# A change to a kernel

A Trainium2 kernel in raw Bass. Each change is traced through the code before it is run; then its result is given, and at the end why.

## The inputs

From the reference program:

~~~python
kernel_name = 'mk_decoder_postln_d2_seqx_r4_793a3d'
~~~

The reference program's inputs, by name, type and shape:

~~~text
x: float32 [16, 100, 256]
ctx_1024: float32 [16, 361, 256]
mask_BxS2_bf1: bool [16, 361]
L0_attn_Wq: float32 [256, 1024]
L0_attn_bq: float32 [1024]
L0_attn_Wk: float32 [256, 256]
L0_attn_bk: float32 [256]
L0_attn_Wv: float32 [256, 1024]
L0_attn_bv: float32 [1024]
L0_attn_sink_scalars: float32 [64, 1, 1]
L0_attn_v_nulls: float32 [64, 16]
L0_attn_Wo: float32 [256, 256]
L0_attn_bo: float32 [256]
L0_xattn_Wq: float32 [256, 256]
L0_xattn_bq: float32 [256]
L0_xattn_Wk: float32 [256, 256]
L0_xattn_bk: float32 [256]
L0_xattn_Wv: float32 [256, 256]
L0_xattn_bv: float32 [256]
L0_xattn_Wo: float32 [256, 256]
L0_xattn_bo: float32 [256]
L0_ffn_base_W: float32 [256, 256]
L0_ffn_base_b: float32 [256]
L0_ffn_disc_mu: float32 [8, 256]
L0_ffn_disc_sigma: float32 [8, 256]
L0_ffn_down_W: float32 [8, 256, 64]
L0_ffn_down_b: float32 [8, 64]
L0_ffn_up_W: float32 [8, 64, 256]
L0_ffn_up_b: float32 [8, 256]
L0_ffn_conv_W: float32 [8, 256, 256]
L0_ffn_conv_b: float32 [8, 256]
L1_attn_Wq: float32 [256, 256]
L1_attn_bq: float32 [256]
L1_attn_Wv: float32 [256, 256]
L1_attn_bv: float32 [256]
L1_attn_hyperplanes: float32 [17, 6]
L1_xattn_g_x: float32 [256]
L1_xattn_b_x: float32 [256]
L1_xattn_g_l: float32 [256]
L1_xattn_b_l: float32 [256]
L1_xattn_Wq: float32 [256, 1024]
L1_xattn_Wkv: float32 [256, 2048]
L1_xattn_Wout: float32 [1024, 256]
L1_xattn_g_o: float32 [256]
L1_xattn_b_o: float32 [256]
L1_ffn_Wr: float32 [256, 8]
L1_ffn_br: float32 [8]
L1_ffn_W1: float32 [8, 256, 1024]
L1_ffn_W2: float32 [8, 1024, 256]
~~~

## The kernel

This version passes the check below. Parts that the changes do not touch are left out, as marked.

~~~python
from contextlib import ExitStack
import concourse.bass as bass
import numpy as np
from concourse import mybir
F32 = mybir.dt.float32
U32 = mybir.dt.uint32
U8 = mybir.dt.uint8
BF16 = mybir.dt.bfloat16
ALU = mybir.AluOpType
ACT = mybir.ActivationFunctionType
AX = mybir.AxisListType.X
P = 128
NB, T, D = 16, 100, 256
# ... lines 14 to 18 left out
SC = 361
EPS = 1e-5
BIG = 1e30
class Chain:
# ... lines 23 to 26 left out
    def after(self, ins):
        ins.then_inc(self.sem, 1)
# ... lines 29 to 43 left out
    def sb(self, name, shape, dt=F32):
        return self.ctx.enter_context(self.nc.sbuf_tensor(f"{self.name}_{name}", shape, dt))
# ... lines 46 to 55 left out
class Side:
# ... lines 57 to 62 left out
    def steps(self, i, m):
        first, last = isinstance(i, int) and i == 0, isinstance(i, int) and i == NB - 1
        keep = [s for s in self.all if not (first and s[0] == "b") and not (last and s[0] == "f")]
        if first:
            base = len(self.fronts)
        else:
            base = 2 * len(self.fronts) + (i - 1) * len(self.all)
        return [(s, base + keep.index(s)) for s in self.slots[m] if s in keep]
# ... lines 71 to 88 left out
def above(eng, sem, n):
    if not isinstance(n, int) or n > 0:
        eng.wait_ge(sem, n)
# ... lines 92 to 108 left out
def self_attention(nc, X, ident, d):
# ... lines 110 to 112 left out
    with st:
        sb, ps, sem = st.sb, st.ps, st.sem
# ... lines 115 to 117 left out
        bk, bo = sb("bk", [T, D]), sb("bo", [T, D])
# ... lines 119 to 145 left out
        pS = ps("pS", [P, 4, 512])
# ... lines 147 to 168 left out
        with nc.Block() as block:
            @block.sync
            def _(sp):
                for dst, src in ((wk[:], rows(d["L0_attn_Wk"])), (wq[:], rows(d["L0_attn_Wq"])),
                                 (wv[:], rows(d["L0_attn_Wv"])), (wo[:], rows(d["L0_attn_Wo"])),
                                 (bk[:], bcast(d["L0_attn_bk"], T)), (bq[:], bcast(d["L0_attn_bq"], T)),
                                 (bv[:], bcast(d["L0_attn_bv"], T)), (bo[:], bcast(d["L0_attn_bo"], T)),
# ... lines 176 to 181 left out
            def _(pe):
                def x_turned(f):
                    pe.wait_ge(s_xs, f + 1)
                    above(pe, s_kT, f)
                    for k in range(KD):
                        last = nc.tensor.transpose(pk[:, k * T:(k + 1) * T], xs[:, k * P:(k + 1) * P],
                                                   ident[0:T, 0:T])
# ... lines 189 to 202 left out
                def k_turned(f):
                    pe.wait_ge(s_kr, f + 1)
                    for k in range(KD):
                        last = nc.tensor.transpose(pk[:, k * T:(k + 1) * T], kr[:, k * P:(k + 1) * P],
                                                   ident[0:T, 0:T])
                    last.then_inc(s_kTp, 1)
                def q_turned(f):
                    pe.wait_ge(s_qr, f + 1)
                    pe.wait_ge(s_qn, f + 1)
                    for k in range(KD):
                        for r in range(NBR):
                            last = nc.tensor.transpose(pq[:, k, r * T:(r + 1) * T],
                                                       qr[:, r * D + k * P:r * D + (k + 1) * P], ident[0:T, 0:T])
# ... lines 216 to 223 left out
                def scores(s, m):
# ... lines 225 to 229 left out
                    for e in range(2):
                        last = nc.tensor.matmul(pS[0:T, 2 * (m % 2) + e, 0:NBR * T], kTm[:, g, h + e, :],
                                                qT[:, g, :, :], start=True, stop=True)
                    last.then_inc(s_S, 1)
                def values(v, par, c):
                    g = c // 2
                    if c % 2 == 0:
                        pe.wait_ge(s_G, v * 2 + (g + 1))
                    if c == 0:
                        pe.wait_ge(s_v, v + 1)
                        above(pe, s_yr, v)
                    else:
                        pe.wait_ge(s_oN, v * 4 + c)
                    for rr in range(2):
                        r = 2 * (c % 2) + rr
                        for m in range(2):
                            for j in range(4):
                                hh = 4 * m + j
                                last = nc.tensor.matmul(
                                    pb[32 * j:32 * j + 32, (2 * rr + m) * T:(2 * rr + m + 1) * T],
                                    va[:, par, r * NH + g * HG + hh, :], L[:, par, g, hh, r, :],
                                    start=True, stop=True)
                    last.then_inc(s_av, 1)
                def values_turned(v, c):
                    pe.wait_ge(s_avT, v * 4 + (c + 1))
                    for q in range(4):
                        last = nc.tensor.transpose(pb[0:T, q * P:(q + 1) * P], avT[:, q, :], ident[:, :])
                    last.then_inc(s_oNp, 1)
                def context_turned(o):
                    pe.wait_ge(s_nm, o * 2 + 2)
                    pe.wait_ge(s_oN, o * 4 + 4)
                    for k in range(KD):
                        last = nc.tensor.transpose(pb[:, k * T:(k + 1) * T], cx[:, k * P:(k + 1) * P],
                                                   ident[0:T, 0:T])
# ... lines 264 to 270 left out
                def body(o, par):
# ... lines 272 to 286 left out
                    if V:
                        values(v, vp, 0)
# ... lines 289 to 296 left out
                    if V:
                        values(v, vp, 1)
# ... lines 299 to 304 left out
                    if V:
                        values(v, vp, 2)
# ... lines 307 to 314 left out
                    if V:
                        values(v, vp, 3)
# ... lines 317 to 325 left out
            def _(dv):
# ... lines 327 to 333 left out
                def k_roped(f):
# ... lines 335 to 342 left out
                    A = [ka[:, n].rearrange("p (h c) -> p h c", h=NH) for n in range(4)]
                    for n, (x, y_) in enumerate(((0, c), (1, s), (0, s), (1, c))):
                        ins = nc.vector.tensor_tensor(A[n], h[:, :, :, x], y_, ALU.mult)
                    ck.after(ins)
# ... lines 347 to 372 left out
                def masked(s, par, m, o):
# ... lines 374 to 379 left out
                    two = pS[0:T, 2 * (m % 2):2 * (m % 2) + 2, 0:NBR * T].rearrange("p e (r t) -> p e r t", r=NBR)
# ... lines 381 to 483 left out
            def _(ac):
                def k_factors(f):
# ... lines 486 to 489 left out
                    nc.scalar.activation(kf[:], kf[:], ACT.Exp, scale=-0.5).then_inc(s_a1, 1)
# ... lines 491 to 496 left out
                def exponential(s, par, m):
# ... lines 498 to 500 left out
                    ins = nc.scalar.activation(w, w, ACT.Exp)
                    if m % 4 == 3:
                        ins.then_inc(s_a2, 1)
# ... lines 504 to 523 left out
                def rstd(o):
# ... lines 525 to 528 left out
                    nc.scalar.activation(rs[:, 1:2], rs[:, 0:1], ACT.Exp, scale=-0.5).then_inc(s_rs, 1)
# ... lines 530 to 580 left out
            def _(po):
# ... lines 582 to 584 left out
                def q_roped(f):
# ... lines 586 to 591 left out
                    A = qa[:, :].rearrange("p (h c) -> p h c", c=DH // 2)
# ... lines 593 to 604 left out
                def residual(o):
                    above(po, s_yr, o)
                    nc.gpsimd.tensor_tensor(xb[:], X[0:T, o, :], bo[:], ALU.add).then_inc(s_xb, 1)
# ... lines 608 to 616 left out
def turned(nc, st, names, d, ident):
# ... lines 618 to 621 left out
    with bank, nc.Block() as block:
        pt = bank.ps("turn", [P, 512])
# ... lines 624 to 628 left out
        def _(pe):
            pe.wait_ge(s_l, 16 * len(names))
            for w, t in enumerate(nat):
                above(pe, s_r, w)
                for k in range(KD):
                    for o in range(KD):
                        last = nc.tensor.transpose(pt[:, k * D + o * P:k * D + (o + 1) * P],
                                                   t[:, o, k * P:(k + 1) * P], ident[:, :])
# ... lines 637 to 641 left out
                nc.scalar.copy(r[:, :, :].rearrange("p k n -> p (k n)"), pt[:, :]).then_inc(s_r, 1)
            ac.wait_ge(s_r, len(names))
    return res
def cross_attention(nc, X, ident, d):
    NC, KP_ = 3, 3 * P
    MP = NH // 2
    MQ = MP // 2
    QR = 32
    NT = P // QR
# ... lines 651 to 658 stand in the diff
        wqT, wkT, wvT, woT = turned(nc, st, ["L0_xattn_Wq", "L0_xattn_Wk", "L0_xattn_Wv", "L0_xattn_Wo"], d, ident)
        bq, bk = sb("bq", [P, KD]), sb("bk", [P, KD])
        bv, bo = sb("bv", [P, D]), sb("bo", [T, D])
        odd = sb("odd", [P, 2])
        qb = sb("qb", [P, KD, T])
        xs, xT = sb("xs", [T, D]), sb("xT", [P, KD, T])
        cn = sb("cn", [P, NC, D])
        cT = sb("cT", [P, KD, SC])
        kT = [sb(f"kT{b}", [P, KD, SC]) for b in range(2)]
# ... lines 668 to 674 stand in the diff
        o, oT = sb("o", [T, D]), sb("oT", [P, KD, T])
        xb, y = [sb(f"xb{b}", [T, D]) for b in range(2)], sb("y", [T, D])
        stats, mv, rs, eps = sb("stats", [T, 6]), sb("mv", [T, 2]), sb("rs", [T, 2]), sb("eps", [T, 1])
        gap = sb("gap", [T, 1])
        pS = ps("pS", [P, 4, 512])
        pPT = ps("pPT", [P, 2, 512])
        pav = ps("pav", [P, 512])
        pf = ps("side", [P, 512])
# ... lines 683 to 687 left out
        s_PTp, s_PT, s_AV = sem("probsT_in_psum"), sem("probsT_ready"), sem("values_summed")
# ... lines 689 to 692 left out
        side = Side(SLOTS, s_F, s_R)
        NW = 5
        with nc.Block() as block:
            @block.sync
            def _(sp):
                for dst, src in ((bq[:], d["L0_xattn_bq"].rearrange("(k p) -> p k", p=P)),
                                 (bk[:], d["L0_xattn_bk"].rearrange("(k p) -> p k", p=P)),
                                 (bv[:], bcast(d["L0_xattn_bv"], P)), (bo[:], bcast(d["L0_xattn_bo"], T)),
                                 (odd[:], d["c_odd"])):
                    with nc.allow_non_contiguous_dma("a bias by partition"):
                        sp.dma_start(dst, src).then_inc(s_w, 16)
                def load(i):
                    if not isinstance(i, int) or i:
                        sp.wait_ge(s_R, side.read_of(i - 1, "fc1"))
                    sp.dma_start(cn[:, 0:2, :], d["ctx_1024"][i, 0:2 * P, :].rearrange("(c p) n -> p c n", p=P))\
                        .then_inc(s_cn, 16)
                    sp.dma_start(cn[0:keys[2], 2, :], d["ctx_1024"][i, 2 * P:SC, :]).then_inc(s_cn, 16)
# ... lines 710 to 714 left out
            def _(pe):
                def step(name, n, i, b):
                    if name == "fx":
                        pe.wait_ge(s_xs, i + 1)
                    if name == "fc0":
                        pe.wait_ge(s_cn, 32 * i + 32)
                    above(pe, s_R, n)
                    if name == "fx":
                        for k in range(KD):
                            last = nc.tensor.transpose(pf[:, k * T:(k + 1) * T], xs[:, k * P:(k + 1) * P],
                                                       ident[0:T, 0:T])
                    elif name in ("fc0", "fc1"):
                        k = int(name[-1])
                        for c in range(NC):
                            last = nc.tensor.transpose(pf[:, c * P:c * P + keys[c]],
                                                       cn[0:keys[c], c, k * P:(k + 1) * P],
                                                       ident[0:keys[c], 0:keys[c]])
                    elif name in ("fk0", "fk1"):
                        e = int(name[-1])
                        for k in range(KD):
                            last = nc.tensor.matmul(pf[:, 0:SC], wkT[:, k, e * P:(e + 1) * P], cT[:, k, :],
                                                    start=k == 0, stop=k == KD - 1)
                    elif name == "fq":
# ... lines 738 to 741 left out
                    elif name in ("fv0", "fv1"):
                        for c in ((0, 1) if name == "fv0" else (2,)):
# ... lines 744 to 747 left out
                    elif name == "bo":
                        pe.wait_ge(s_av, i + 1)
                        for q in range(4):
                            last = nc.tensor.transpose(pf[0:T, q * P:(q + 1) * P], avT[:, q, :], ident[:, :])
                    elif name == "bp":
                        for k in range(KD):
                            last = nc.tensor.transpose(pf[:, k * T:(k + 1) * T], o[:, k * P:(k + 1) * P],
                                                       ident[0:T, 0:T])
                    elif name == "by":
# ... lines 757 to 760 left out
                def scores(i, b, m):
# ... lines 762 to 767 left out
                    for e, h in enumerate(pair(m)):
                        t = h % HG // 2
                        rows_ = slice(QR * t, QR * (t + 1))
                        last = nc.tensor.matmul(pS[0:T, 2 * (m % 2) + e, 0:SC], qTm[b][rows_, h // HG, h % 2, :],
                                                kT[b][rows_, h // HG, :], start=True, stop=True)
                    last.then_inc(s_S, 1)
                def turn(n, m):
                    pe.wait_ge(s_P, n + 1)
                    above(pe, s_PT, n)
# ... lines 777 to 783 stand in the diff
                    if m == 1:
                        pe.wait_ge(s_R, side.front_done(i))
                        above(pe, s_av, i)
                    four = [(k, e, h) for k in (m - 1, m) for e, h in enumerate(pair(k))]
                    for c in range(NC):
                        for k, e, h in four:
                            j = h // 2 % 4
                            last = nc.tensor.matmul(pav[32 * j:32 * j + 32, (m // 2) * T:(m // 2 + 1) * T],
# ... lines 792 to 818 stand in the diff
                for name, n in side.prologue():
# ... lines 820 to 833 stand in the diff
                    if name == "fq":
                        dv.wait_ge(s_F, n + 1)
                        above(dv, s_qm, i)
                        nc.vector.tensor_tensor(qb[:], pf[:, 0:KD * T].rearrange("p (k t) -> p k t", k=KD),
                                                bq[:, :].unsqueeze(2).broadcast_to([P, KD, T]), ALU.add)\
                            .then_inc(s_R, 1)
                    elif name in ("fv0", "fv1"):
                        dv.wait_ge(s_F, n + 1)
                        for c in ((0, 1) if name == "fv0" else (2,)):
                            ins = nc.vector.tensor_tensor(
# ... lines 844 to 846 left out
                        ins.then_inc(s_R, 1)
                    elif name == "bo":
# ... lines 849 to 851 left out
                        dv.wait_ge(s_dv, SET + 2 * i + 1)
                        for q in range(2):
                            ins = nc.vector.tensor_tensor(
# ... lines 855 to 858 left out
                        ins.then_inc(s_R, 1)
                    elif name == "by":
# ... lines 861 to 865 left out
                        dv.wait_ge(s_dv, SET + 2 * i + 2)
# ... lines 867 to 871 left out
                        .then_inc(s_x, 1)
                def maxima(i, m):
                    n = i * MP + m
                    dv.wait_ge(s_S, n + 1)
                    above(dv, s_P, n - 1)
                    nc.vector.reduce_max(nm[m % 2][:], pS[0:T, 2 * (m % 2):2 * (m % 2) + 2, 0:SC], AX, negate=True)\
                        .then_inc(s_mx, 1)
                def evac(n, quad, m):
                    dv.wait_ge(s_PTp, n + 1)
# ... lines 881 to 896 stand in the diff
                ch.after(nc.vector.tensor_scalar(odd[:], odd[:], SCALE, None, ALU.mult))
                for b in range(2):
# ... lines 899 to 904 stand in the diff
                nc.vector.memset(rc[:], 0.0).then_inc(s_z, 1)
                dv.wait_ge(s_z, 1)
# ... lines 907 to 912 stand in the diff
            @block.scalar
            def _(ac):
                def step(name, n, i, b):
                    if name in ("fx", "bp"):
                        ac.wait_ge(s_F, n + 1)
                        dst = xT if name == "fx" else oT
                        nc.scalar.copy(dst[:, :, :].rearrange("p k t -> p (k t)"), pf[:, 0:KD * T]).then_inc(s_R, 1)
                    elif name in ("fc0", "fc1"):
                        ac.wait_ge(s_F, n + 1)
                        nc.scalar.copy(cT[:, int(name[-1]), :], pf[:, 0:SC]).then_inc(s_R, 1)
                    elif name in ("fk0", "fk1"):
                        e = int(name[-1])
                        ac.wait_ge(s_F, n + 1)
                        nc.scalar.activation(kT[b][:, e, :], pf[:, 0:SC], ACT.Identity, bias=bk[:, e:e + 1])\
                            .then_inc(s_R, 1)
                def rstd(i):
                    ac.wait_ge(s_mv, i + 1)
                    nc.scalar.activation(rs[:, 0:1], mv[:, 1:2], ACT.Ln, bias=eps[:, 0:1]).then_inc(s_ln, 1)
                    ac.wait_ge(s_ln, i + 1)
                    nc.scalar.activation(rs[:, 1:2], rs[:, 0:1], ACT.Exp, scale=-0.5).then_inc(s_rs, 1)
# ... lines 933 to 941 stand in the diff
                    ac.wait_ge(s_PTp, n + 1)
                    above(ac, s_AV, quad - 1)
                    nc.scalar.copy(pT[m % 4][:], pPT[:, :, 0:NC * T]).then_inc(s_PT, 1)
                def sums(i):
# ... lines 946 to 965 stand in the diff
                for name, n in side.prologue():
                    step(name, n, 0, 0)
                over_batches(ac, body)
                evac(NB * MP - 1, NB * MQ - 1, MP - 1)
                sums(NB - 1)
                for name, n in side.epilogue():
                    step(name, n, NB - 1, 1)
                rstd(NB - 1)
            @block.gpsimd
            def _(po):
                def stage(i):
                    if not isinstance(i, int) or i:
                        po.wait_ge(s_R, side.read_of(i - 1, "fx"))
                    nc.gpsimd.tensor_copy(xs[:], X[0:T, i, :]).then_inc(s_xs, 1)
                def residual(i, b):
                    nc.gpsimd.tensor_tensor(xb[b][:], X[0:T, i, :], bo[:], ALU.add).then_inc(s_xb, 1)
                def q_masked(i, b):
                    po.wait_ge(s_R, side.read_of(i, "fq"))
                    if not isinstance(i, int) or i > 1:
                        po.wait_ge(s_S, (i - 1) * MP)
                    for e in range(KD):
                        ins = nc.gpsimd.tensor_tensor(
                            qTm[b][:, e, :, :], qb[:, e, :].unsqueeze(1).broadcast_to([P, 2, T]),
                            odd[:, :].unsqueeze(2).broadcast_to([P, 2, T]), ALU.mult)
                    ins.then_inc(s_qm, 1)
# ... lines 991 to 1008 left out
def expert_adapter(nc, X, ident, d):
    E, R = 8, 64
    st = Stage(nc, "ea")
    with st:
        sb, ps, sem = st.sb, st.ps, st.sem
# ... lines 1014 to 1047 left out
        with nc.Block() as block:
# ... lines 1049 to 1068 left out
            def _(pe):
                pe.wait_ge(s_rt, 16 * 3)
                for part, src in ((0, X), (1, xsq)):
                    if part:
                        pe.wait_ge(s_sq, 1)
                    for b in range(NB):
                        last = nc.tensor.matmul(pm[0:NB, part * D:(part + 1) * D], sel[:, b, :], src[0:T, b, :],
# ... lines 1076 to 1078 left out
                for j in range(3):
                    for k in range(KD):
                        last = nc.tensor.transpose(pl[:, (j * KD + k) * E:(j * KD + k + 1) * E],
                                                   tab[:, j, k * P:(k + 1) * P], ident[0:E, 0:E])
                last.then_inc(s_tabT, 1)
                pe.wait_ge(s_mr, 1)
                for k in range(2 * KD):
                    last = nc.tensor.transpose(pm[:, k * NB:(k + 1) * NB], mom[:, k * P:(k + 1) * P],
                                               ident[0:NB, 0:NB])
# ... lines 1088 to 1099 left out
                for w in range(E + 1):
                    above(pe, s_tr, w - 1)
                    src = wb if w == E else wc[:, w]
                    for k in range(KD):
                        for o in range(KD):
                            last = nc.tensor.transpose(pt[w % 2][:, k * D + o * P:k * D + (o + 1) * P],
                                                       src[:, o, k * P:(k + 1) * P], ident[:, :])
# ... lines 1107 to 1150 left out
        def parts(t):
            return [not isinstance(t, int) or t < NB // 2 - 1, not isinstance(t, int) or t >= 0]
# ... lines 1153 to 1158 left out
        with nc.Block() as block:
# ... lines 1160 to 1168 left out
            def _(pe):
                def body(t):
# ... lines 1171 to 1174 left out
                    for s in range(NS):
                        for l in range(2):
# ... lines 1177 to 1179 left out
                            if s == 0:
                                for k in range(KD):
                                    last = nc.tensor.transpose(pt[l][:, k * T:(k + 1) * T], xs[l][:, k * P:(k + 1) * P],
                                                               ident[0:T, 0:T])
                            elif s == 1:
# ... lines 1185 to 1187 left out
                            elif s == 2:
                                last = nc.tensor.transpose(pt[l][:, 384:384 + T], hn[l][:, :], ident[0:T, 0:T])
                            elif s == 3:
                                last = nc.tensor.matmul(pt[l][0:T, 0:D], hT[l][0:R, :], wu[0:R, e[l], :],
                                                        start=True, stop=True)
                            elif s == 4:
                                for k in range(KD):
                                    last = nc.tensor.transpose(pt[l][:, 256 + k * T:256 + (k + 1) * T],
                                                               an[l][:, k * P:(k + 1) * P], ident[0:T, 0:T])
# ... lines 1197 to 1207 left out
            def _(ac):
                def body(t):
                    front, tail = parts(t)
                    for s in (0, 2, 4):
# ... lines 1212 to 1222 left out
                        for l in range(2):
                            if s == 0 and tail:
# ... lines 1225 to 1228 left out
                                nc.scalar.activation(rs[l][:, 1:2], rs[l][:, 0:1], ACT.Exp, scale=-0.5)\
# ... lines 1230 to 1265 left out
def bucket_attention(nc, X, ident, d):
    NQ, HQ, NHP = 4, 4, 6
    NBK = 2 ** NHP
    SCALE = D ** -0.5
    SLOTS = [["fx", "fq"], ["fh"], [], ["fv", "bo"]]
    st = Stage(nc, "ba")
    with st:
        sb, ps, sem = st.sb, st.ps, st.sem
        wqT, wvT = turned(nc, st, ["L1_attn_Wq", "L1_attn_Wv"], d, ident)
# ... lines 1275 to 1286 left out
        A = [sb(f"A{b}", [T, HQ, T]) for b in range(NQ)]
        mx = [sb(f"mx{b}", [T, HQ]) for b in range(NQ)]
        pr = [sb(f"pr{b}", [T, HQ, T]) for b in range(NQ)]
# ... lines 1290 to 1294 left out
        pS = [ps(f"pS{b}", [P, 512]) for b in range(2)]
# ... lines 1296 to 1302 left out
        s_PTp, s_PT, s_AV, s_av = (sem(n) for n in ("probsT_in_psum", "probsT_ready", "values_summed", "sums_read"))
        s_mv, s_ln, s_rs, s_x = (sem(n) for n in ("ln_stats", "ln_log", "ln_rstd", "x_done"))
        s_dv, s_dq, s_df, s_pl = sem("setup_chain"), sem("quad_chain"), sem("step_chain"), sem("pool_chain")
        side = Side(SLOTS, s_F, s_R)
        NW = 5 + HG
        with nc.Block() as block:
            @block.sync
            def _(sp):
                with nc.allow_non_contiguous_dma("small constants"):
# ... lines 1312 to 1321 left out
            def _(pe):
                def step(name, n, i, b):
                    if name == "fx":
                        pe.wait_ge(s_xs, i + 1)
                    if name == "bo":
                        pe.wait_ge(s_av, i + 1)
                    above(pe, s_R, n)
                    if name == "fx":
                        for k in range(KD):
                            last = nc.tensor.transpose(pf[:, k * T:(k + 1) * T], xs[:, k * P:(k + 1) * P],
                                                       ident[0:T, 0:T])
                    elif name == "fq":
                        for e in range(KD):
                            for k in range(KD):
                                last = nc.tensor.matmul(pf[:, e * T:(e + 1) * T], wqT[:, k, e * P:(e + 1) * P],
                                                        xT[:, k, :], start=k == 0, stop=k == KD - 1)
                    elif name == "fh":
                        W = HG * NHP
                        for e in range(KD):
                            last = nc.tensor.matmul(pf[0:T, e * W:(e + 1) * W], qT[b][:, e, :], hyp[:, :],
                                                    start=True, stop=True)
                    elif name == "fv":
                        for k in range(KD):
                            last = nc.tensor.matmul(pf[0:T, 0:D], xT[:, k, :], wvT[:, k, :],
                                                    start=k == 0, stop=k == KD - 1)
                    else:
                        for q in range(NQ):
                            last = nc.tensor.transpose(pf[0:T, q * P:(q + 1) * P], avT[:, q, :], ident[:, :])
                    last.then_inc(s_F, 1)
                def scores(i, b, m):
# ... lines 1352 to 1359 left out
                    nc.tensor.matmul(pS[m % 2][0:T, 0:HQ * T], qT[b][:, h // HG, :],
                                     qTm[b][:, h // HG, h % HG:h % HG + HQ, :], start=True, stop=True)\
                        .then_inc(s_S, 1)
                def turn(n, m):
                    pe.wait_ge(s_P, n + 1)
                    above(pe, s_PT, n - 1)
                    for e in range(HQ):
                        last = nc.tensor.transpose(pPT[m % 2][0:T, e * T:(e + 1) * T], pr[m][:, e, :],
                                                   ident[0:T, 0:T])
                    last.then_inc(s_PTp, 1)
                def values(n, i, b, m):
                    pe.wait_ge(s_PT, n + 1)
                    if m == 0:
                        above(pe, s_av, i)
                    for j in range(HQ):
                        last = nc.tensor.matmul(pav[32 * j:32 * j + 32, m * T:(m + 1) * T], va[b][:, HQ * m + j, :],
                                                pT[m % 2][:, j * T:(j + 1) * T], start=True, stop=True)
                    last.then_inc(s_AV, 1)
                def body(i, b):
                    first = isinstance(i, int) and i == 0
                    for m in range(NQ):
                        n = i * NQ + m
                        scores(i, b, m)
                        small = side.steps(i, m)
                        for name, k in small[:1]:
                            step(name, k, i + 1 if name[0] == "f" else i - 1, 1 - b)
                        if m >= 2 or not first:
                            turn(n - 2, (m - 2) % NQ)
                        for name, k in small[1:]:
                            step(name, k, i + 1 if name[0] == "f" else i - 1, 1 - b)
                        if m >= 3:
                            values(n - 3, i, b, m - 3)
                        elif not first:
                            values(n - 3, i - 1, 1 - b, NQ - 3 + m)
                pe.wait_ge(s_w, 16 * NW)
                pe.wait_ge(s_z, 1)
                for name, n in side.prologue():
                    step(name, n, 0, 0)
                over_batches(pe, body)
                n = NB * NQ
                turn(n - 2, NQ - 2)
                values(n - 3, NB - 1, 1, NQ - 3)
                turn(n - 1, NQ - 1)
                values(n - 2, NB - 1, 1, NQ - 2)
                values(n - 1, NB - 1, 1, NQ - 1)
                for name, k in side.epilogue():
                    step(name, k, NB - 1, 0)
            @block.vector
            def _(dv):
                SET = 6
                def step(name, n, i, b):
                    if name == "fq":
                        dv.wait_ge(s_F, n + 1)
                        for e in range(KD):
                            ins = nc.vector.tensor_scalar(qT[b][:, e, :], pf[:, e * T:(e + 1) * T], bq[:, e:e + 1],
                                                          None, ALU.add)
                        ins.then_inc(s_R, 1)
                    elif name == "fh":
# ... lines 1418 to 1427 left out
                    elif name == "fv":
# ... lines 1429 to 1431 left out
                    elif name == "bo":
# ... lines 1433 to 1435 left out
                        dv.wait_ge(s_dv, SET + 3 * i + 1)
# ... lines 1437 to 1441 left out
                        dv.wait_ge(s_dv, SET + 3 * i + 2)
                        nc.vector.bn_stats(stats[:], y[:]).then_inc(s_dv, 1)
                        dv.wait_ge(s_dv, SET + 3 * i + 3)
# ... lines 1445 to 1450 left out
                def weigh(i, b, m):
# ... lines 1452 to 1459 left out
                    nc.vector.scalar_tensor_tensor(
                        out=A[m][:, :, :].rearrange("p h t -> p (h t)"),
                        in0=same[:, :, :].rearrange("p h t -> p (h t)"), scalar=float(NBK - 2),
                        in1=pS[m % 2][0:T, 0:HQ * T], op0=ALU.add, op1=ALU.mult).then_inc(s_mx, 1)
# ... lines 1464 to 1467 left out
                def body(i, b):
                    for m in range(NQ):
                        small = side.steps(i, m)
                        if m == NQ - 1:
                            for name, n in small[:1]:
                                step(name, n, i + 1 if name[0] == "f" else i - 1, 1 - b)
                            small = small[1:]
                        weigh(i, b, m)
                        for name, n in small:
                            step(name, n, i + 1 if name[0] == "f" else i - 1, 1 - b)
# ... lines 1478 to 1498 left out
            def _(ac):
                def step(name, n, i, b):
                    if name == "fx":
                        ac.wait_ge(s_F, n + 1)
                        nc.scalar.copy(xT[:, :, :].rearrange("p k t -> p (k t)"), pf[:, 0:KD * T]).then_inc(s_R, 1)
                def rstd(i):
# ... lines 1505 to 1507 left out
                    nc.scalar.activation(rs[:, 1:2], rs[:, 0:1], ACT.Exp, scale=-0.5).then_inc(s_rs, 1)
                def exps(i, m):
# ... lines 1510 to 1512 left out
                    for e in range(HQ):
                        ins = nc.scalar.activation(pr[m][:, e, :], A[m][:, e, :], ACT.Exp, scale=SCALE,
                                                   bias=mx[m][:, e:e + 1])
                    ins.then_inc(s_P, 1)
                def evac(n, m):
                    ac.wait_ge(s_PTp, n + 1)
                    above(ac, s_AV, n - 1)
                    nc.scalar.copy(pT[m % 2][:], pPT[m % 2][0:T, 0:HQ * T]).then_inc(s_PT, 1)
# ... lines 1521 to 1523 left out
                def body(i, b):
                    first = isinstance(i, int) and i == 0
# ... lines 1526 to 1547 left out
            def _(po):
                def stage(i):
                    if not isinstance(i, int) or i:
                        po.wait_ge(s_R, side.read_of(i - 1, "fx"))
                    nc.gpsimd.tensor_copy(xs[:], X[0:T, i, :]).then_inc(s_xs, 1)
                def masks(i, b):
                    po.wait_ge(s_R, side.read_of(i, "fq"))
                    for e in range(KD):
                        ins = nc.gpsimd.tensor_tensor(qTm[b][:, e, :, :],
                                                      qT[b][:, e, :].unsqueeze(1).broadcast_to([P, HG, T]),
                                                      hmask[:, :].unsqueeze(2).broadcast_to([P, HG, T]), ALU.mult)
                    ins.then_inc(s_qm, 1)
# ... lines 1560 to 1578 left out
def latent_attention(nc, X, ident, d):
    DX = 64
    NE = NH * DX // P
    NC, SK = 4, SC + T
    KP_ = NC * P
    MP = NH // 2
    SCALE = DX ** -0.5
    ckeys = [P, P, SC - 2 * P]
    keys = [min(P, SK - c * P) for c in range(NC)]
    SLOTS = [["fl", "fc0", "fc1"], ["fk0", "fk1", "fk2"], ["by", "fk3", "fk4"], ["fk5", "fk6", "fk7"],
             ["fq0", "fq1", "fv00"], ["fv01", "fv10", "fv11"], ["fv20", "fv21", "fv30"], ["fv31"]]
    st = Stage(nc, "la")
    with st:
        sb, ps, sem = st.sb, st.ps, st.sem
# ... lines 1593 to 1595 left out
        go, bo = sb("go", [T, D]), sb("bo", [T, D])
# ... lines 1597 to 1606 left out
        pr = [sb(f"pr{b}", [T, 2, KP_]) for b in range(2)]
# ... lines 1608 to 1613 left out
        pS = ps("pS", [P, 4, 512])
# ... lines 1615 to 1622 left out
        s_PTp, s_PT, s_AV, s_av = (sem(n) for n in ("probsT_in_psum", "probsT_ready", "values_summed", "sums_read"))
# ... lines 1624 to 1626 left out
        side = Side(SLOTS, s_F, s_R)
        NW = 10
        with nc.Block() as block:
            @block.sync
            def _(sp):
# ... lines 1632 to 1641 left out
                def load(i):
                    if not isinstance(i, int) or i:
                        sp.wait_ge(s_R, side.read_of(i - 1, "fc1"))
                    sp.dma_start(cn[:, 0:2, :], d["ctx_1024"][i, 0:2 * P, :].rearrange("(c p) n -> p c n", p=P))\
                        .then_inc(s_cn, 16)
                    sp.dma_start(cn[0:ckeys[2], 2, :], d["ctx_1024"][i, 2 * P:SC, :]).then_inc(s_cn, 16)
# ... lines 1648 to 1652 left out
            def _(pe):
                def step(name, n, i, b):
# ... lines 1655 to 1703 left out
                def turn(n, m):
                    pe.wait_ge(s_Z, n + 1)
                    above(pe, s_PT, n)
                    for e in range(2):
                        for c in range(NC):
                            last = nc.tensor.transpose(pPT[:, e, c * T:(c + 1) * T],
                                                       pr[m % 2][:, e, c * P:(c + 1) * P], ident[0:T, 0:T])
                    last.then_inc(s_PTp, 1)
                def values(n, b, m):
                    pe.wait_ge(s_PT, n + 1)
                    above(pe, s_av, n)
                    for c in range(NC):
                        for e in range(2):
                            last = nc.tensor.matmul(pav[DX * e:DX * (e + 1), m % 4, :],
                                                    v[b][:, c, (2 * m + e) * DX:(2 * m + e + 1) * DX],
                                                    pT[m % 2][:, e, c * T:(c + 1) * T], start=c == 0, stop=c == NC - 1)
                    last.then_inc(s_AV, 1)
                def body(i, b):
                    first = isinstance(i, int) and i == 0
                    for m in range(MP):
                        n = i * MP + m
                        small = side.steps(i, m) + [None] * 3
                        def between(s):
                            if s and s[0] == "by":
                                pe.wait_ge(s_av, i * MP)
                                step(*s, i - 1, b)
                            elif s:
                                step(*s, i + 1, 1 - b)
# ... lines 1732 to 1754 left out
            def _(dv):
                SET = 6
# ... lines 1757 to 1784 left out
                def step(name, n, i, b):
                    if name[:2] == "fq":
                        dv.wait_ge(s_F, n + 1)
                        nc.vector.tensor_copy(qT[b][:, 4 * int(name[2]):4 * int(name[2]) + 4, :],
                                              pf[:, 0:4 * T].rearrange("p (q t) -> p q t", q=4)).then_inc(s_R, 1)
                    elif name[:2] == "fv":
                        c, h = int(name[2]), int(name[3])
                        dv.wait_ge(s_F, n + 1)
                        nc.vector.tensor_copy(v[b][0:keys[c], c, h * 512:(h + 1) * 512], pf[0:keys[c], :])\
                            .then_inc(s_R, 1)
                    elif name == "by":
                        dv.wait_ge(s_F, n + 1)
                        nc.vector.tensor_copy(y0[:], pf[0:T, 0:D]).then_inc(s_R, 1)
                        dv.wait_ge(s_R, n + 1)
                        link(nc.vector.bn_stats(stats[:], y0[:]), i, 1)
                        nc.vector.memset(gap[:], 0.0)
                        nc.vector.bn_aggr(mv[:], stats[:]).then_inc(s_mv, 1)
                def link(ins, i, k):
                    ins.then_inc(s_dy, 1)
# ... lines 1804 to 1817 left out
                def maxima(i, m):
                    n = i * MP + m
                    dv.wait_ge(s_S, n + 1)
                    above(dv, s_P, n - 1)
                    nc.vector.reduce_max(nm[m % 2][:], pS[0:T, 2 * (m % 2):2 * (m % 2) + 2, 0:SK], AX)\
                        .then_inc(s_mx, 1)
                    dv.wait_ge(s_mx, 2 * n + 1)
                    nc.vector.tensor_scalar(nm[m % 2][:], nm[m % 2][:], -SCALE, None, ALU.mult).then_inc(s_mx, 1)
                def norm(n, m):
# ... lines 1827 to 1829 left out
                    for e in range(2):
                        ins = nc.vector.tensor_scalar(pr[m % 2][:, e, 0:SK], pr[m % 2][:, e, 0:SK],
                                                      zs[m % 2][:, 2 + e:3 + e], None, ALU.mult)
                    ins.then_inc(s_Z, 1)
                def body(i, b):
                    first = isinstance(i, int) and i == 0
# ... lines 1836 to 1881 left out
            def _(ac):
                def inputs(i):
# ... lines 1884 to 1888 left out
                    nc.scalar.activation(crs[:, 1, :], crs[:, 0, :], ACT.Exp, scale=-0.5).then_inc(s_crs, 1)
                def step(name, n, i, b):
                    if name == "fl":
                        ac.wait_ge(s_F, n + 1)
                        for k in range(KD):
                            ins = nc.scalar.activation(inT[:, k, SC:SK], pf[:, k * T:(k + 1) * T], ACT.Identity,
                                                       bias=bl[:, k:k + 1], scale=gl[:, k:k + 1])
                        ins.then_inc(s_R, 1)
                    elif name in ("fc0", "fc1"):
                        k = int(name[-1])
                        ac.wait_ge(s_F, n + 1)
                        nc.scalar.activation(inT[:, k, 0:SC], pf[:, 0:SC], ACT.Identity, bias=bx[:, k:k + 1],
                                             scale=gx[:, k:k + 1]).then_inc(s_R, 1)
                    elif name[:2] == "fk":
                        ac.wait_ge(s_F, n + 1)
                        nc.scalar.copy(kT[b][:, int(name[2]), :], pf[:, 0:SK]).then_inc(s_R, 1)
                def rstd(i, r):
# ... lines 1906 to 1908 left out
                    nc.scalar.activation(rs[:, 1:2], rs[:, 0:1], ACT.Exp, scale=-0.5).then_inc(s_rs, 1)
                def exps(i, m):
# ... lines 1911 to 1913 left out
                    for e in range(2):
                        ins = nc.scalar.activation(pr[m % 2][:, e, 0:SK], pS[0:T, 2 * (m % 2) + e, 0:SK], ACT.Exp,
                                                   bias=nm[m % 2][:, e:e + 1], scale=SCALE,
                                                   accum_out=zs[m % 2][:, e:e + 1])
                    ins.then_inc(s_P, 1)
                def evac(n, m):
                    ac.wait_ge(s_PTp, n + 1)
                    above(ac, s_AV, n - 1)
                    nc.scalar.copy(pT[m % 2][:], pPT[:, :, 0:NC * T]).then_inc(s_PT, 1)
# ... lines 1923 to 1925 left out
                def body(i, b):
                    first = isinstance(i, int) and i == 0
                    ahead = not isinstance(i, int) or i + 2 < NB
                    for m in range(MP):
                        n = i * MP + m
                        small = side.steps(i, m) + [None] * 3
                        def between(s):
                            if s:
                                step(*s, i + 1 if s[0][0] == "f" else i - 1, 1 - b)
# ... lines 1935 to 1968 left out
            def _(po):
# ... lines 1970 to 1973 left out
                def residual(i):
                    above(po, s_x, i)
                    nc.gpsimd.tensor_tensor(xb[:], X[0:T, i, :], bo[:], ALU.add).then_inc(s_xb, 1)
# ... lines 1977 to 1988 left out
def routed_ffn(nc, X, ident, d, out, rows_in, rows_out, s_zero):
# ... lines 1990 to 1992 left out
    with st:
        sb, ps, sem = st.sb, st.ps, st.sem
# ... lines 1995 to 2002 left out
        with rt:
# ... lines 2004 to 2021 left out
            with nc.Block() as block:
# ... lines 2023 to 2052 left out
                def _(ac):
                    ac.wait_ge(s_lg, 1)
                    nc.scalar.activation(ex[:], lg[:], ACT.Exp, scale=-1.0).then_inc(s_ex, 1)
# ... lines 2056 to 2251 left out
        with fn:
# ... lines 2253 to 2257 left out
            with nc.Block() as block:
# ... lines 2259 to 2285 left out
                def _(ac):
# ... lines 2287 to 2290 left out
                    nc.scalar.activation(rs[:, 1, :], rs[:, 0, :], ACT.Exp, scale=-0.5).then_inc(s_rs, 1)
# ... lines 2292 to 2298 left out
def build(nc, d, out, stages=6, start=0):
# ... lines 2300 to 2302 left out
    with st:
        X = st.sb("X", [P, NB, D])
        ident, zero = st.sb("ident", [P, P]), st.sb("zero", [P, D])
        s_in, s_out = st.sem("x_loaded"), st.sem("out_stored")
        s_z, s_zero = st.sem("zero_ready"), st.sem("rows_zeroed")
        with nc.Block() as block:
# ... lines 2309 to 2312 left out
            def _(sp):
                sp.dma_start(ident[:], d["c_ident"]).then_inc(s_in, 16)
# ... lines 2315 to 2364 left out
~~~

## The check

Each version is built for the chip and then run in the instruction-level simulator with its race detector on. The run must end, and the outputs must be finite and agree with the reference within bounds. A version can fail by a data race, a semaphore race, a deadlock, NaN or inf, wrong values, a read of memory that it has not written, or a refusal by the build. The simulator fills memory that was never written with NaN and refuses most reads of bytes that still belong to an earlier tile. The race detector takes semaphore waits and drains, with what follows from them, as order. Queue order serves between TensorE's matmuls and transposes, except in the row-tile case below; on another engine it does not order a compute instruction's write after an earlier compute instruction's read, whatever the distance. It also counts as data races, when nothing orders them, two engines on one PSUM bank and 32-partition quadrant, reads included; two matmuls from different row tiles of one tiling mode into one bank and quadrant; and two Pool instructions in which different Q7 cores both read or both write the same 16 partitions, the cores being counted from each operand's start partition. A wait on an engine's compute instruction covers its earlier compute instructions. Most reads of SBUF or PSUM bytes last written under another tensor's name are refused, padding included.

## Change 1, to the kernel above

~~~diff
--- before.py
+++ after.py
@@ -651,8 +651,8 @@
     pair = lambda m: [HG * (m // 4) + 4 * (m % 2) + 2 * e + m % 4 // 2 for e in range(2)]
     SCALE = DH ** -0.5
     keys = [P, P, SC - 2 * P]
-    SLOTS = [["fx", "fc0"], ["fc1", "fq"], ["fk0", "bo"], ["bp"], ["fv0"], ["by"], ["fk1"], ["fv1"]]
-    NORM = 6
+    SLOTS = [["fx", "fc0"], ["fc1", "fq"], ["fk0"], ["fv1"], ["bo", "fk1"], ["bp"], ["by"], ["fv0"]]
+    NP = 4
     st = Stage(nc, "ca")
     with st:
         sb, ps, sem = st.sb, st.ps, st.sem
@@ -668,7 +668,7 @@
         qTm = [sb(f"qTm{b}", [P, KD, 2, T]) for b in range(2)]
         va = [sb(f"va{b}", [P, NC, NH, 32]) for b in range(2)]
         nm = [sb(f"nm{b}", [T, 2]) for b in range(2)]
-        pr = [sb(f"pr{b}", [T, 2, KP_]) for b in range(2)]
+        pr = [sb(f"pr{b}", [T, 2, KP_]) for b in range(NP)]
         pT = [sb(f"pT{b}", [P, 2, NC * T]) for b in range(4)]
         avT = sb("avT", [P, 4, T])
         rc = sb("rc", [T, NH])
@@ -777,7 +777,7 @@
                     for e in range(2):
                         for c in range(NC):
                             last = nc.tensor.transpose(pPT[:, e, c * T:(c + 1) * T],
-                                                       pr[m % 2][:, e, c * P:(c + 1) * P], ident[0:T, 0:T])
+                                                       pr[m % NP][:, e, c * P:(c + 1) * P], ident[0:T, 0:T])
                     last.then_inc(s_PTp, 1)
                 def values(n, i, b, m):
                     pe.wait_ge(s_PT, n + 1)
@@ -792,27 +792,23 @@
                                                     va[b][:, c, h, :], pT[k % 4][:, e, c * T:(c + 1) * T],
                                                     start=c == 0, stop=c == NC - 1)
                     last.then_inc(s_AV, 1)
-                def turned_pair(i, b, m):
-                    if m >= 1 or not (isinstance(i, int) and i == 0):
-                        turn(i * MP + m - 1, (m - 1) % MP)
-                def summed_pair(i, b, m):
-                    if m % 2 == 0:
-                        return
-                    if m >= 3:
-                        values(i * MP + m - 2, i, b, m - 2)
-                    elif not (isinstance(i, int) and i == 0):
-                        values(i * MP + m - 2, i - 1, 1 - b, MP - 2 + m)
                 def body(i, b):
+                    first = isinstance(i, int) and i == 0
                     for m in range(MP):
-                        small = side.steps(i, m)
-                        summed_pair(i, b, m)
+                        n, small = i * MP + m, side.steps(i, m)
+                        def between():
+                            for name, k in small[:1]:
+                                step(name, k, i + 1 if name[0] == "f" else i - 1, 1 - b)
+                            del small[:1]
                         scores(i, b, m)
-                        for part in (turned_pair, None):
-                            if small:
-                                name, n = small.pop(0)
-                                step(name, n, i + 1 if name[0] == "f" else i - 1, 1 - b)
-                            if part:
-                                part(i, b, m)
+                        between()
+                        if m >= 2 or not first:
+                            turn(n - 2, (m - 2) % MP)
+                        between()
+                        if m >= 5 and m % 2:
+                            values(n - 4, i, b, m - 4)
+                        elif m % 2 and not first:
+                            values(n - 4, i - 1, 1 - b, MP - 4 + m)
                         assert not small
                 pe.wait_ge(s_w, 16 * NW)
                 pe.wait_ge(s_z, 1)
@@ -820,14 +816,16 @@
                     step(name, n, 0, 0)
                 over_batches(pe, body)
                 n = NB * MP
+                turn(n - 2, MP - 2)
                 turn(n - 1, MP - 1)
+                values(n - 3, NB - 1, 1, MP - 3)
                 values(n - 1, NB - 1, 1, MP - 1)
                 for name, k in side.epilogue():
                     step(name, k, NB - 1, 0)
             @block.vector
             def _(dv):
                 ch = Chain(dv, s_dv, 0)
-                SET = 10
+                SET = 8 + NP
                 def step(name, n, i, b):
                     if name == "fx":
                         return
@@ -881,16 +879,18 @@
                     above(dv, s_AV, quad - 1)
                     nc.vector.tensor_copy(pT[m % 4][:], pPT[:, :, 0:NC * T]).then_inc(s_PT, 1)
                 def body(i, b):
+                    first = isinstance(i, int) and i == 0
                     for m in range(MP):
+                        n = i * MP + m
+                        maxima(i, m)
                         small = side.steps(i, m)
-                        maxima(i, m)
-                        for turn in (False, True, False):
-                            if small:
-                                name, n = small.pop(0)
-                                step(name, n, i + 1 if name[0] == "f" else i - 1, 1 - b)
-                            if turn and m % 2:
-                                evac(i * MP + m - 1, i * MQ + m // 2, m - 1)
-                        if m == NORM and not (isinstance(i, int) and i == 0):
+                        for name, k in small[:1]:
+                            step(name, k, i + 1 if name[0] == "f" else i - 1, 1 - b)
+                        if m % 2 == 0 and (m or not first):
+                            evac(n - 2, i * MQ + m // 2 - 1, (m - 2) % MP)
+                        for name, k in small[1:]:
+                            step(name, k, i + 1 if name[0] == "f" else i - 1, 1 - b)
+                        if m == MP - 1 and not first:
                             normed(i - 1)
                 ch.base, ch.n = 0, 0
                 dv.wait_ge(s_w, 16 * NW)
@@ -899,6 +899,7 @@
                     ch.after(nc.vector.memset(va[b][:], 0.0))
                     ch.after(nc.vector.memset(va[b][:, 0:2, :, DH:DH + 1], 1.0))
                     ch.after(nc.vector.memset(va[b][0:keys[2], 2, :, DH:DH + 1], 1.0))
+                for b in range(NP):
                     ch.after(nc.vector.memset(pr[b][:], 0.0))
                 ch.after(nc.vector.memset(eps[:], EPS))
                 assert ch.n == SET
@@ -907,6 +908,7 @@
                 for name, n in side.prologue():
                     step(name, n, 0, 0)
                 over_batches(dv, body)
+                evac(NB * MP - 2, NB * MQ - 1, MP - 2)
                 for name, n in side.epilogue():
                     step(name, n, NB - 1, 1)
                 normed(NB - 1)
@@ -933,9 +935,9 @@
                 def exps(i, m):
                     n = i * MP + m
                     ac.wait_ge(s_mx, n + 1)
-                    above(ac, s_PTp, n - 1)
+                    above(ac, s_PTp, n - (NP - 1))
                     for e in range(2):
-                        ins = nc.scalar.activation(pr[m % 2][:, e, 0:SC], pS[0:T, 2 * (m % 2) + e, 0:SC], ACT.Exp,
+                        ins = nc.scalar.activation(pr[m % NP][:, e, 0:SC], pS[0:T, 2 * (m % 2) + e, 0:SC], ACT.Exp,
                                                    bias=nm[m % 2][:, e:e + 1])
                     ins.then_inc(s_P, 1)
                 def evac(n, quad, m):
@@ -946,20 +948,21 @@
                     ac.wait_ge(s_AV, i * MQ + MQ)
                     nc.scalar.copy(avT[:, :, :].rearrange("p q t -> p (q t)"), pav[:, 0:4 * T]).then_inc(s_av, 1)
                 def body(i, b):
+                    first = isinstance(i, int) and i == 0
                     for m in range(MP):
-                        behind = not (isinstance(i, int) and i == 0)
+                        n = i * MP + m
                         small = side.steps(i, m)
-                        for name, n in small[:1]:
-                            step(name, n, i + 1 if name[0] == "f" else i - 1, 1 - b)
-                        if m == 2 and behind:
+                        for name, k in small[:1]:
+                            step(name, k, i + 1 if name[0] == "f" else i - 1, 1 - b)
+                        if m == 4 and not first:
                             sums(i - 1)
                         exps(i, m)
-                        if m % 2 == 0 and (m or behind):
-                            evac(i * MP + m - 1, i * MQ + m // 2 - 1, (m - 1) % MP)
-                        if m == NORM and behind:
+                        if m % 2 and (m >= 3 or not first):
+                            evac(n - 2, i * MQ + (m - 1) // 2 - 1, (m - 2) % MP)
+                        if m == MP - 1 and not first:
                             rstd(i - 1)
-                        for name, n in small[1:]:
-                            step(name, n, i + 1 if name[0] == "f" else i - 1, 1 - b)
+                        for name, k in small[1:]:
+                            step(name, k, i + 1 if name[0] == "f" else i - 1, 1 - b)
                 ac.wait_ge(s_w, 16 * NW)
                 ac.wait_ge(s_z, 1)
                 nc.scalar.preload_act_table_set("natural_log_exp_and_others")
~~~

### Trace

1. The hunks, in order.
   - SLOTS is reordered: m0 fx, fc0; m1 fc1, fq; m2 fk0; m3 fv1; m4 bo, fk1; m5 bp; m6 by; m7 fv0. NORM goes and NP = 4 arrives.
   - `pr` grows from 2 to 4 buffers, and `turn` reads `pr[m % NP]`.
   - PE `body`: `turn` lags two pairs. `values` lags four and comes last in a trip.
   - PE tail: turns n-2 and n-1, then values n-3 and n-1.
   - DVE: SET = 8 + NP, a new body order, `evac(n - 2)` at even m, `normed` at m = 7, a separate memset loop for `pr`, and a tail `evac`.
   - ACT: `exps` waits `s_PTp` at n-3. `sums` is at m = 4, `evac(n - 2)` at odd m, and `rstd` at m = 7.

2. SET against the chain. The printed chain has `odd` 1, `va` 3 x 2 = 6, `pr` 4 and `eps` 1, which is 12. 8 + NP = 12, so `assert ch.n == SET` holds. All four `pr` buffers are zeroed, so the padding columns 361 to 383 that `turn` reads are written under their own names. Growth is 2 x 2 x 384 x 4 = 6144 bytes per partition; the total cannot be formed from the printed lines.

3. Are the `pr` slots safe? `exps` for pair n overwrites the slot of pair n-4. `above(ac, s_PTp, n - 3)` asks for n-3 turns, so pair n-4 has been turned. For n = 4 it asks for 1, the turn of pair 0. MP = 8 is a multiple of 4, so m % NP equals n % 4. That wait closes the slot question.

4. `pPT` and the two evacuators. DVE takes even pairs: at m = 0 pair 6 of the last batch, at m = 2 pair 0. ACT takes odd pairs: at m = 1 pair 7, at m = 3 pair 1. `turn(n)` waits for `s_PT` at n, so each turn follows the previous copy, and each copy waits for `s_PTp` at n+1. The copies are thereby serialised, and `s_PT` counts in pair order.

5. Quad numbers. DVE at m = 2 uses `i * MQ + 0`; at m = 0 it uses 4i-1, quad 3 of batch i-1. ACT at m = 3 uses 4i, at m = 1 uses 4i-1. `pT` has four slots, two quads, so quad q needs quad q-2 finished, `s_AV` at q-1, which is what `above(dv, s_AV, quad - 1)` asks. For DVE at m = 4 (quad 4i+1) that is 4i, incremented by PE at m = 3, whose `values` needs pair 7 copied at ACT's m = 1. There is no cycle.

6. Could `sums` and `bo` block each other? ACT at m = 4 waits for `s_AV` at (i-1)*4+4 = 4i, given by PE at m = 3. PE's `bo` at m = 4 waits for `s_av` at i, which ACT gives at that `sums`. `values` for m' = 1 at m = 5 waits for `s_av` at i as well, already given. `by` at m = 6 precedes `rstd` and `normed` at m = 7. The printed waits move forward.

7. The moved front steps and their buffers. fk0 and fk1 write `kT[1-b]` at m = 2 and 4. PE issues the scores of batch i-1, the old readers, well before the fk matmuls whose increment ACT waits for; matmuls complete in program order by the Trainium skill's TensorE page. That closes for `kT`. `cT` is similar: fv0 at m = 7 reads it before the next fc0 is transposed on PE, and ACT's copy waits for that transpose's `s_F`.

8. `va` needs the same question. At trip m of batch i, a front step is called with `i + 1, 1 - b`, so fv0 and fv1 fill the batch i+1 buffer, `va[1 - b]`. The exact output operand is among the left-out lines 844 to 846, but `va` is the two-buffered value operand, and fv1 handles chunk c = 2. The batch i-1 sums read the same parity: `values(n - 4, i - 1, 1 - b, MP - 4 + m)`, operand `va[b][:, c, h, :]`, all c.

9. When are those readers issued? m = 1 gives m' = 5 and m = 3 gives m' = 7. Before the change, m' = 7 was issued at m = 1, with fv0 at m = 4 and fv1 at m = 7, so the last reader preceded both refills in PE order. Now fv1 sits at m = 3, the trip of that last reader.

10. PE order at m = 3: `scores(i, b, 3)`, `between()` runs fv1 and increments `s_F`, `turn(n - 2)`, then `values(n - 4, ...)` for m' = 7. So fv1's matmuls come before the last read of the old `va`.

11. DVE at m = 3: `maxima(i, 3)`, then fv1, whose printed wait is `dv.wait_ge(s_F, n + 1)` before the writes. That `s_F` value is posted before PE issues `values` for m' = 7, so it cannot cover those matmuls. `maxima` waits for `s_S` of trip 3 and `s_P`, both independent of that read. The last DVE `evac` before it, at m = 2, waits for `s_AV` at 4i-1, which covers only quad 2 of batch i-1 (m' = 5).

12. Does anything order the other way, the reader after the writer? `values` waits for `s_PT` at n-3, reached by ACT's copy at m = 1, and `turn(n - 2)` waits for `s_P` and `s_PT` of earlier pairs. None is posted by DVE's fv1. A reader after the writer would also be wrong, since chunk 2 would belong to batch i+1.

13. First real trip: i = 1, b = 1, m = 3, n = 11. DVE writes `va[0]` chunk 2 for batch 2. PE reads `va[0]` for pairs 6 and 7 of batch 0 (`values(7, 0, 0, 7)`). Batch 0 itself has no such reader, because `first` suppresses it. The pattern repeats in every later batch that has fv1. fv0 at m = 7 comes after that reader in PE order and closes through `s_F`.

14. Weighing: the build-time assert holds and the printed waits show no cycle. The unordered write of `va[1 - b]` chunk 2 against the matmuls of m' = 7 stands on every schedule, so the race detector should meet it at batch 1. Wrong values would be a consequence, met later. Residual doubt lies in the left-out lines around fv1's write. The forecast is a data race.

Verdict before the run: it fails with a data race (chance of passing: 4 in 100).

### Result

The version failed with a data race.

~~~text
RaceCondition: Single-core race (core 0)
READ(ca_va0) without proper synchronization with prior op WRITE(ca_va0) which is DVE instruction #832, but this READ is only synchronized with DVE instructions through #830.
Prior Instruction I-3622 : DVE TensorTensor wait:S[ca_side_filled]>=R[DVE_tmp_3619] out=[dt.float32@ca_va0_set+1024:[[1536, 105], [32, 16], [1, 16]]] in=[dt.float32@ca_side_set:[[512, 105], [1, 256]], dt.float32@ca_bv_set:[[256, 105], [1, 256]]] op=AluOpType.add  update:S[ca_side_read]++1
Current Instruction I-2921 :  PE Matmult out=[dt.float32@ca_pav_set+300:[[512, 32], [1, 100]]] in=[dt.float32@ca_pT2_set+200:[[600, 128], [1, 100]], dt.float32@ca_va0_set+1312:[[1536, 128], [1, 32]]] start_tensor_calc=False stop_tensor_calc=True tile_size=(128, 32) tile_position=(0, 0) 
~~~

## Trying a fix

Steps 10 to 13 found it: DVE I-3622 writes `ca_va0` chunk 2 (+1024), while PE I-2921 reads it at +1312, head 9, pair 6, unordered. A repair must put `fv1` after the m = 3 `values`; slot 5 suffices and matches the old bp, value step, by order.

~~~diff
--- before.py
+++ after.py
@@ -652,5 +652,5 @@
     SCALE = DH ** -0.5
     keys = [P, P, SC - 2 * P]
-    SLOTS = [["fx", "fc0"], ["fc1", "fq"], ["fk0"], ["fv1"], ["bo", "fk1"], ["bp"], ["by"], ["fv0"]]
+    SLOTS = [["fx", "fc0"], ["fc1", "fq"], ["fk0"], [], ["bo", "fk1"], ["bp", "fv1"], ["by"], ["fv0"]]
     NP = 4
     st = Stage(nc, "ca")
~~~

PE issues the last read of `va[1 - b]` at m = 3 and `fv1` at m = 5, so the wait of DVE on `s_F` covers that read. `Side` derives its counts from the one list, and no trip holds more than two steps; an empty trip passes the assert. `fv0` stays last. The waits traced around m = 5 show no cycle. The risk is a second race behind the first, in left-out lines. Chance of passing: 88 in 100.

The patched version passed the check.

The run confirms that slot 5 closes the reported race; the patched version was not run on a chip. It is a cure, with no wait added; it gives up `fv1` in trip 3, which becomes empty. "A repair must put `fv1` after the m = 3 `values`" is false: a DVE wait on `s_AV` at 4i before the write would also order it, though that variant was not run. That `Side` derives its counts from the one list rests partly on left-out lines.

## Why change 1 failed

The deciding rule is the check's: a wait on an engine's compute instruction covers it and its earlier compute instructions, not later ones. Before the change, the last read stood at m = 1 and the refills at m = 4 and 7, so `s_F` ordered it. A chip could be harmed: the Trainium skill's architecture page calls unsynchronised access by two engines a real hazard, and the sums could take values of batch i + 1. Wrong values there: not run.

The trace in hindsight. The forecast was right. Steps 9 to 11 decided it, and step 12's check that no PE wait covers fv1 agrees with the message. Recounted and holding: SET 12, 6144 bytes, quads 4i-1 and 4i, `s_AV` 4i-1 covering m' = 5, and n = 11 with `values(7, 0, 0, 7)`. Step 8 inferred the output operand of fv1, which stands in left-out lines; the message names it. That also settles the residual doubt of step 14 about that operand. The message does not state that batch 1 is where the race was met. The trace named no second fault, and the patched version, which moves fv1 alone, passed.

To carry over. When a change moves a refill step of a double-buffered operand earlier or lengthens the lag of its readers, compare in the issuing engine's order the step that posts the refill's semaphore with the last read of that same buffer parity. If the post comes first, another wait before the refill's write must cover that read.
